# A change to a kernel

A Trainium2 kernel in raw Bass. Each change is traced through the code before it is run; then its result is given, and at the end why.

## The inputs

From the reference program:

~~~python
kernel_name = 'mk_vit_tower_d2_tok_img768_r4_172b73'
~~~

The reference program's inputs, by name, type and shape:

~~~text
x: float32 [128, 3, 64, 64]
L0_tok_ln_gamma: float32 [3840]
L0_tok_ln_beta: float32 [3840]
L0_tok_W: float32 [192, 3840]
L0_tok_b: float32 [192]
L0_attn_w_qkv: float32 [576, 192]
L0_attn_b_qkv: float32 [576]
L0_attn_w_proj: float32 [192, 192]
L0_attn_b_proj: float32 [192]
L0_ffn_gate_w: float32 [192, 4]
L0_ffn_gate_b: float32 [4]
L0_ffn_gate_center: float32 [4]
L0_ffn_w1: float32 [4, 192, 768]
L0_ffn_b1: float32 [4, 768]
L0_ffn_w2: float32 [4, 768, 192]
L0_ffn_b2: float32 [4, 192]
L1_attn_w_key: float32 [512, 192]
L1_attn_w_value: float32 [512, 192]
L1_attn_w_query: float32 [512, 192]
L1_attn_w_gate: float32 [8, 192]
L1_attn_w_out: float32 [192, 512]
L1_ffn_w_fc: float32 [192, 6144]
L1_ffn_w_proj: float32 [6144, 192]
L1_ffn_w_gate: float32 [192, 8]
~~~

## The kernel

This version passes the check below. Parts that the changes do not touch are left out, as marked.

~~~python
from contextlib import ExitStack
import concourse.bass as bass
from concourse import mybir
F32 = mybir.dt.float32
BF16 = mybir.dt.bfloat16
I32 = mybir.dt.int32
I16 = mybir.dt.int16
U32 = mybir.dt.uint32
ALU = mybir.AluOpType
ACT = mybir.ActivationFunctionType
AX = mybir.AxisListType
IMGS, CH, SIDE = 128, 3, 64
# ... lines 13 to 15 left out
TOKS = IMGS * NTOK
DIM = 192
# ... lines 18 to 21 left out
HEADS, HD = 12, 16
K1 = DIM - 128
ROUND = 12582912.0
# ... lines 25 to 33 stand in the diff
UPW = HID + HID // 2
TILES0 = (TOKS + E0 * 127) // 128
TILES1 = (2 * TOKS + E1 * 127) // 128
NH1, DK1 = 8, 64
C_ID, C_TRI, C_ONE = 0, 128, 256
C_PA, C_PB, C_KE, C_KO = 384, 385, 386, 387
C_DEC, C_SEL = 388, 404
C_IOTA = 420
C_TILE = 428
C_P = 468
C_IOTA128 = 471
C_SEG = C_IOTA128 + 128
C_END = C_SEG + E0 * 16 + E1 * 32
AQ_BANKS = (0, 1, 2, 5)
COLS = (-1, 1, 0, 2)
TRIPLES = [(P, b) for b in COLS for P in range(2)]
TOK_ROWS = (0, 3, 1, 2)
SUM_AT = {"y0": 0, "y3": 6, "m2": 2, "y1": 4, "y2": 0}
# ... lines 52 to 65 stand in the diff
          gate0_w, gate0_b, ffn0_a, ffn0_b, ffn0_2, ffn0_b2, lin_q, lin_kT, lin_vT, lin_oT, lin_gT,
          gate1_w, ffn1_a, ffn1_b, ffn1_2, rows0, rows1, made0, made1, out):
    with ExitStack() as ctx:
        def sb(name, shape, dt=F32):
            return ctx.enter_context(nc.sbuf_tensor(name, shape, dt))
        sems = {}
        def sem(name):
            if name not in sems:
                sems[name] = ctx.enter_context(nc.semaphore(name))
            return sems[name]
        cst = sb("cst", [128, C_END])
# ... lines 77 to 80 left out
        arena = sb("arena", [128, 33024])
        stat = sb("stat", [128, 512])
        def view(off, shape, dt=F32, parts=slice(0, 128)):
            words = 1
            for n in shape:
                words *= n
            if dt in (BF16, I16):
                words //= 2
            v = arena[parts, off:off + words]
            if dt != F32:
                v = v.bitcast(dt)
            if len(shape) == 2:
                v = v.rearrange("p (a b) -> p a b", a=shape[0])
            if len(shape) == 3:
                v = v.rearrange("p (a b c) -> p a b c", a=shape[0], b=shape[1])
            if len(shape) == 4:
                v = v.rearrange("p (a b c d) -> p a b c d", a=shape[0], b=shape[1], c=shape[2])
            return v
# ... lines 99 to 105 stand in the diff
        w_un = view(at, [6, DIM]); at += 6 * DIM
        wg = view(at, [NCHUNK, DIM]); at += NCHUNK * DIM
        blkbuf = view(at, [4, 4, BFEAT]); at += 16 * BFEAT
# ... lines 109 to 131 left out
        low = sb("low", [128, 7, DIM])
        identb_sb = sb("identb", [128, 128], BF16)
        pbc = sb("pbc", [128, 2, DIM])
# ... lines 135 to 150 left out
        rt = sb("rt", [128, 1664])
# ... lines 152 to 164 left out
        at = E1 * HCH * DIM
# ... lines 166 to 180 left out
        PT = view(at, [TOKS]); at += TOKS
# ... lines 182 to 203 left out
        def one_hot(F):
            cols = 16 * F["E"] * F["sel"]
            return rt[:, 512:512 + cols // 2].bitcast(BF16)
# ... lines 207 to 215 stand in the diff
        rsum, rmin, rmax = view(24576, [192]), view(24768, [192]), stat[:, 288:480]
        Ee = S.rearrange("p a b -> p (a b)")
        vbd = view(0, [16 * HEADS, 4, 16])
        wx = view(18432, [8 * HEADS, 2, 16])
        wTr = view(26880, [16 * HEADS, 32])
        o1 = view(6144, [16, DIM]); aq = view(9216, [16, DIM], BF16)
        aqT0 = view(10752, [TOKS], BF16); aqT1 = view(11776, [TOKS], BF16)
        pp = view(12800, [16, DIM])
        pq = view(15872, [16, DIM])
        ps = ctx.enter_context(nc.psum_tensor("ps", [128, 8, 512], F32))
        def o_of(tq):
            return half_ps[tq // 2][:, 4 * DIM * (tq % 2):4 * DIM * (tq % 2) + 4 * DIM]
        def turned_to(dst, tq):
            return dst[:, 512 * tq:512 * tq + 512].rearrange("p (t j c) -> p j t c", t=4, j=4)
        def turned_from(src):
            return src.rearrange("p (j t c) -> p j t c", t=4, j=4)
        def o1_of(tq):
            return o1[:, 4 * tq:4 * tq + 4, :].rearrange("p j (h d) -> p h j d", h=HEADS)
        half_ps = [ps[:, b:b + 3, :].rearrange("p a b -> p (a b)") for b in (0, 5)]
        block = ctx.enter_context(nc.Block())
        def sum_ps(name, j):
            return ps[:, SUM_AT[name] + j // 2, DIM * (j % 2):DIM * (j % 2) + DIM]
        def tok_ps(t):
            return sum_ps(f"y{t // GRID}", t % GRID)
# ... lines 240 to 246 stand in the diff
            r = 64 * (i % 2) if stage == 2 else 0
            return xT1[r:r + K1, 512 * i:512 * i + 512]
        def lin_ps(t):
            return ps[:, (6, 7, 0)[t // 2 % 3], DIM * (t % 2):DIM * (t % 2) + DIM]
        def gate_ps(n):
            at = 432 + 16 * n
            E = (E0, E1)[n]
# ... lines 254 to 256 left out
        def qk_ps(n, parts):
            return ps[parts, QK_BANKS[n % 4], :]
        @block.sync
        def _(sp):
# ... lines 261 to 281 left out
            sp.dma_start(cst[:], consts).then_inc(sem("cst_in"), 16)
# ... lines 283 to 286 left out
            for tile, part, row, n in QKV_TILES:
                sp.dma_start(wnat[part:part + n, tile, :], qkv_w[row:row + n, :]).then_inc(sem("wnat_in"), 16)
                col = 128 * tile + part
                sp.dma_start(wT1[K1:K1 + 1, col:col + n], qkv_b[:, row:row + n]).then_inc(sem("bias_in"), 16)
# ... lines 291 to 297 left out
            sp.dma_start(gate_b[:], gate0_w[DIM:DIM + 1, :].to_broadcast([128, E0])).then_inc(sem("gate_in"), 16)
            sp.dma_start(gate_c[:], gate0_b.to_broadcast([128, E0])).then_inc(sem("gate_in"), 16)
# ... lines 300 to 328 left out
            sp.dma_start(b2_all, ffn0_b2.to_broadcast([128, E0 * DIM])).then_inc(sem("b2_in"), 16)
# ... lines 330 to 334 left out
            for dst, src in ((wqn, lin_q), (wkT0, lin_kT[0:128]), (wkT1[0:K1], lin_kT[128:DIM]), (wvT0, lin_vT[0:128]),
                             (wvT1[0:K1], lin_vT[128:DIM]), (woT, lin_oT), (wgT0, lin_gT[0:128]), (wgT1[0:K1], lin_gT[128:DIM])):
                sp.dma_start(dst, src).then_inc(sem("lin_in"), 16)
# ... lines 338 to 348 left out
            def link(ins):
                steps[0] += 1
                ins.then_inc(sem("pool_step"), 1)
                pool.wait_ge(sem("pool_step"), steps[0])
            pool.memset(xT1[K1:128, :], 1.0).then_inc(sem("ones_row"), 1)
            pool.wait_ge(sem("ones_row"), 1)
# ... lines 355 to 376 left out
            pool.wait_ge(sem("o_ps"), 4)
            pool.memset(aqT1[K1:K1 + 3], 1.0).then_inc(sem("ones_row"), 1)
# ... lines 379 to 400 left out
        def _(act):
            steps = [0]
            def link(ins):
                steps[0] += 1
                ins.then_inc(sem("act_step"), 1)
                act.wait_ge(sem("act_step"), steps[0])
# ... lines 407 to 413 left out
            for n, (P, b) in enumerate(TRIPLES + [(None, 0), (None, 1)]):
                if n >= 4:
                    act.wait_ge(sem("beta_added"), n - 3)
                for c in range(3):
                    src, col = (w_un[:, 3 * b + c, :], 54 + 3 * b + c) if P is None else (w_sh[:, w_chunk(P, b) + c, :], 30 + w_chunk(P, b) + c)
# ... lines 419 to 421 left out
            act.activation(tok_bc[:], ps[:, 4:6, 0:DIM], ACT.Copy).then_inc(sem("tok_bc_ready"), 1)
# ... lines 423 to 426 left out
            def all_norms(n):
                act.wait_ge(sem("near_xn"), 5 + 2 * n)
                for i in range(4):
                    for t in range(4 * i, 4 * i + 4):
                        ins = act.activation(xn[:, t, :], h[:, t, :], ACT.Identity, bias=stat[:, 480 + t:481 + t], scale=stat[:, 464 + t:465 + t])
# ... lines 432 to 435 left out
            def turned(n):
                i = TOK_ROWS[n]
                act.wait_ge(sem("xT_ps"), n + 1)
                for x, rws, off in ((xT0, slice(0, 128), 0), (xT1, slice(0, K1), 1)):
                    if n < 3 or off == 0:
                        act.activation(of_row(x[rws], i), ps[rws, TURN_AT[i] + off, :].rearrange("p (j b) -> p b j", j=4),
                                       ACT.Copy).then_inc(sem(f"xT{off}_ready"), 1)
# ... lines 443 to 447 left out
            for t in range(5):
                ins = act.activation(wnat[:, t, :], wnat[:, t, :], ACT.Copy, scale=stat[:, 80 + t:81 + t])
            ins.then_inc(sem("wfq_ready"), 1)
            act.wait_ge(sem("wT_ps"), 1)
            act.activation(wT0[:, 0:512], ps[:, 6, :], ACT.Copy)
            act.activation(wT0[:, 512:576], ps[:, 7, 0:64], ACT.Copy)
            act.activation(wT1[0:K1, 0:512], ps[0:K1, 2, :], ACT.Copy)
            act.activation(wT1[0:K1, 512:576], ps[0:K1, 3, 0:64], ACT.Copy).then_inc(sem("wT_ready"), 1)
            def transposed(stage):
                for i in range(4):
                    bank = turn_bank(stage, i)
                    act.wait_ge(sem("xT_ps"), 4 * stage + i + 1)
# ... lines 460 to 475 stand in the diff
                    act.wait_ge(sem("qkv_ps"), n + 1)
                    act.activation(v_sb[:, 2 * (n - 12):2 * (n - 12) + 2, :],
                                   ps[:, V_BANKS[n - 12], 0:2 * DIM].rearrange("p (a b) -> p a b", a=2),
# ... lines 479 to 488 stand in the diff
            first_norms(2)
            for mt in range(3):
                queries(1, mt)
            turned(2)
# ... lines 493 to 504 stand in the diff
                    act.activation(wrow[:, c, x, :], ones[0:96, :], ACT.Copy, scale=stat[0:96, col:col + 1])
            act.wait_ge(sem("gate_in"), 96)
            for n in range(2):
                act.activation(gate_neg[n][0][:], gate_w0[n][:], ACT.Copy, scale=-1 / DIM)
                ins = act.activation(gate_neg[n][1][:], gate_w1[n][0:K1], ACT.Copy, scale=-1 / DIM)
            ins.then_inc(sem("wproj_ready"), 1)
            act.wait_ge(sem("scalars"), 1)
            part_of = [(slice(1536 * x, 1536 * x + 1536), slice(96 * x, 96 * x + 96)) for x in range(2)]
            Sh = Ee[:, 1536:3072]
            link(act.activation(Sh, Sh, ACT.Identity, bias=stat[:, 10:11], scale=stat[:, 504:505]))
            act.activation(dist[:, 1536:3072], Sh, ACT.Relu, bias=stat[:, 505:506]).then_inc(sem("lev_act"), 1)
            act.wait_ge(sem("lev_act"), 1)
            v_rows = v_sb.rearrange("p t (h d) -> p (t h) d", h=HEADS)
            def on_diagonal(j, part):
                act.wait_ge(sem("r_ready"), 1)
                b = part_of[part][1]
                act.activation(vbd[:, b, j, :], v_rows[:, b], ACT.Copy, scale=stat[:, 244 + j:245 + j]).then_inc(sem("v_act"), 1)
            def powers(part):
                act.wait_ge(sem("q_ready"), part + 1)
                act.activation(half_ps[part].bitcast(I32), nq[:, part_of[part][0]], ACT.Copy,
                               scale=8388608.0, bias=157.0 * 8388608.0).then_inc(sem("power_ready"), 1)
            def squares(part):
                c = part_of[part][0]
                act.wait_ge(sem("r_ready"), part + 2)
                act.activation(Ee[:, c], dist[:, c], ACT.Square, scale=-1.0, bias=stat[:, 506:507]).then_inc(sem("power_ready"), 1)
            def guess(part):
                act.wait_ge(sem("exp_int"), part + 1)
                link(act.activation(half_ps[part], Ee[:, part_of[part][0]], ACT.Ln, scale=2.0 ** -30))
                act.activation(half_ps[part], half_ps[part], ACT.Exp, scale=-1.0).then_inc(sem("guess"), 1)
            def thirds(part):
                act.wait_ge(sem("ratio"), part + 1)
                c = part_of[part][0]
                act.activation(Ee[:, c], Ee[:, c].bitcast(I32), ACT.Copy, scale=4 / 3).then_inc(sem("thirds"), 1)
            values(4, 6)
            powers(0)
            squares(0)
            values(6, 8)
            act.wait_ge(sem("v_act"), 8)
# ... lines 543 to 554 left out
            act.wait_ge(sem("wp_ps"), 1)
            for n in range(2):
                g0, g1 = gate_ps(n)
# ... lines 558 to 563 stand in the diff
                                     bias=stat[:, 10:11], scale=stat[:, 504:505])
            link(ins)
            act.activation(aq[:, 8:16].rearrange("p a b -> p (a b)"), o1[:, 8:16].rearrange("p a b -> p (a b)"), ACT.Relu,
                           bias=stat[:, 505:506]).then_inc(sem("aq_act"), 1)
            for tq in range(4):
                act.wait_ge(sem("aqT_ps"), tq + 1)
                act.activation(turned_to(aqT1[0:K1], tq), turned_from(ps[0:K1, 6 + tq % 2, :].bitcast(BF16)[:, 0:512]),
                               ACT.Copy).then_inc(sem("aq_act"), 1)
            act.wait_ge(sem("scalars"), 3)
            half = pp[:, 8:16].rearrange("p a b -> p (a b)")
            link(act.activation(half, half, ACT.Identity, bias=stat[:, 10:11], scale=stat[:, 7:8]))
            link(act.activation(half, half, ACT.Relu, bias=stat[:, 14:15], scale=-1.0))
            act.activation(half, half, ACT.Identity, bias=stat[:, 9:10], scale=-1.0).then_inc(sem("pp_act"), 1)
            def hot_rows(F):
                hot = in_tile(F)
                act.wait_ge(sem("hot"), F["n"] + 1)
                act.activation(hot[:, :, 1, :], hot[:, :, 0, :], ACT.Copy, scale=cst[:, C_P:C_P + 1]).then_inc(sem("hot_rows"), 1)
# ... lines 581 to 621 left out
            act.activation(stat[:, 501:502], stat[:, 500:501], ACT.Exp, scale=-1.0).then_inc(sem("gate_exp"), 1)
# ... lines 623 to 630 left out
        def _(pe):
# ... lines 632 to 634 left out
            def transposes(i):
# ... lines 636 to 644 left out
                for j in range(4):
                    mm = pe.transpose(ps[0:K1, bank + 1, 128 * j:128 * j + 128], xn[:, 4 * row + j, 128:DIM], ident)
                mm.then_inc(sem("xT_ps"), 1)
            def turn_rows(stage, i, ready):
# ... lines 649 to 655 left out
                for j in range(4):
                    mm = pe.transpose(ps[0:K1, bank + 1, 128 * j:128 * j + 128], h[:, 4 * i + j, 128:DIM], ident)
                mm.then_inc(sem("xT_ps"), 1)
            def logits(F, i):
# ... lines 660 to 665 left out
                for t in range(4 * i, 4 * i + 4):
                    cols = slice(128 * t, 128 * t + 128)
                    pe.matmul(lg[:, t, :], xT0[:, cols], gate_w0[n][:], start=True, stop=False, skip_group_check=True)
                    mm = pe.matmul(lg[:, t, :], xT1[:, cols], gate_w1[n][:], start=False, stop=True, skip_group_check=True)
                if i == 3:
                    mm.then_inc(sem("lg_ps"), 1)
            def spread(n, bank, turn_bank):
                pe.wait_ge(sem("mm_ready"), n + 1)
# ... lines 674 to 680 left out
            def part(name, j, strip, rows, w, b, c):
                left[name, j] -= 1
                mm = pe.matmul(sum_ps(name, j), xs[rows, strip, 2 * j + b, 128 * c:128 * c + 128], w[rows],
# ... lines 684 to 700 left out
            def turned_weights(c, kw):
                for t in range(5):
                    nr = 128 if t < 4 else 64
                    o = ps[0:kw.stop - kw.start, 6 - 4 * c + t // 4, 128 * (t % 4):128 * (t % 4) + nr]
                    mm = pe.transpose(o, wnat[0:nr, t, kw], ident[0:nr, 0:nr])
                return mm
            for n, (name, strip, P) in enumerate((("y0", 1, 1), ("y3", 3, 0), ("m2", 2, 2), ("y1", 1, 0), ("y2", 3, 1))):
# ... lines 708 to 715 left out
                for b in COLS:
# ... lines 717 to 730 left out
                    if (name, b) == ("y2", 2):
# ... lines 732 to 734 left out
                        turned_weights(0, slice(0, 128))
                    for c, j in columns(b):
                        w = w_row[:, 3 * (b + 1) + c, :] if P == 2 else w_of(P, b, c)
                        mm = part(name, j, strip, slice(0, 128), w, b, c)
                mm.then_inc(sem("tok_ps"), 1)
            pe.wait_ge(sem("m2_out"), 1)
            turned_weights(1, slice(128, DIM)).then_inc(sem("wT_ps"), 1)
            pe.wait_ge(sem("wT_ready"), 1)
# ... lines 743 to 756 stand in the diff
                    pe.matmul(qk_ps(n, slice(0, 128)), wT0[:, w], of_row(xT0, QK_ROWS[g]), start=True, stop=False)
                    pe.matmul(qk_ps(n, slice(0, 128)), wT1[:, w], of_row(xT1[0:K1 + 1], QK_ROWS[g]), start=False,
# ... lines 759 to 766 stand in the diff
                        pe.matmul(o, xT0[:, cols], wT0[:, 384:576], start=True, stop=False)
                        mm = pe.matmul(o, xT1[0:K1 + 1, cols], wT1[:, 384:576], start=False, stop=True)
                    mm.then_inc(sem("qkv_ps"), 1)
# ... lines 770 to 791 stand in the diff
            transposes(2)
# ... lines 793 to 804 stand in the diff
            psb = [ps[:, b, :].bitcast(BF16) for b in range(8)]
            identb = identb_sb[:]
            for c in range(2):
                pe.transpose(psb[3][:, 96 * c:96 * c + 96], wp_bf[:, c, 0:128], identb[0:96, 0:96])
                pe.transpose(psb[3][0:K1, DIM + 96 * c:DIM + 96 * c + 96], wp_bf[:, c, 128:DIM], identb[0:96, 0:96])
            for c in range(2):
                for n, o in enumerate((ps[:, 4, 0:DIM], ps[:, 4, DIM:2 * DIM], ps[:, 3, DIM:2 * DIM])):
                    pe.matmul(o[:, 96 * c:96 * c + 96], wrow[:, c, n, :], ident[0:96, 0:96], start=True, stop=True)
            for n in range(2):
                for x, (o, rows, w) in enumerate(zip(gate_ps(n), (128, K1), (gate_w0[n], gate_w1[n]))):
                    pe.matmul(o, ident[0:rows, 0:rows], w[0:rows], start=True, stop=False, skip_group_check=True)
                    pe.matmul(o, ones[:, 0:rows], gate_neg[n][0][:], start=False, stop=False, skip_group_check=True)
                    pe.matmul(o, ones[0:K1, 0:rows], gate_neg[n][1][:], start=False, stop=True, skip_group_check=True)
            pe.transpose(ps[:, 4, 400:400 + E0 * HCH], b1_rows[:], ident[0:E0 * HCH, 0:E0 * HCH]).then_inc(sem("wp_ps"), 1)
            pe.wait_ge(sem("v_act"), 8)
            for tq in range(4):
                pe.wait_ge(sem("wTr_ready"), tq + 1)
                pe.wait_ge(sem("v_act"), 12 if tq < 2 else 16)
                o = o_of(tq)
# ... lines 824 to 830 stand in the diff
            spread(1, 4, 3)
            pe.wait_ge(sem("aq_ready"), 1)
            pe.wait_ge(sem("aq_act"), 1)
            for tq in range(4):
                for j in range(4):
                    pe.transpose(psb[AQ_BANKS[tq]][:, 128 * j:128 * j + 128], aq[:, 4 * tq + j, 0:128], identb)
                if tq >= 2:
                    pe.wait_ge(sem("aq_act"), tq)
                for j in range(4):
                    mm = pe.transpose(psb[6 + tq % 2][0:K1, 128 * j:128 * j + 128], aq[:, 4 * tq + j, 128:DIM], identb)
                mm.then_inc(sem("aqT_ps"), 1)
            pe.wait_ge(sem("aqT_ready"), 4)
            pe.wait_ge(sem("aq_act"), 5)
            pe.wait_ge(sem("ones_row"), 2)
# ... lines 845 to 847 left out
            for t in range(NTOK):
                o = ps[:, t // 2, DIM * (t % 2):DIM * (t % 2) + DIM]
                pe.matmul(o, a0[:, :, t], wpT0[:], start=True, stop=False)
                mm = pe.matmul(o, a1[:, :, t], wpT1[:], start=False, stop=True)
                if t % 2:
                    mm.then_inc(sem("p_ps"), 1)
            spread(2, 6, 7)
            def router(F):
                n, E = F["n"], F["E"]
                pe.wait_ge(sem("chosen"), n + 1)
                cols = E * 16 * F["sel"]
                pe.matmul(ps[:, 6, 0:cols], ones_bf[:], one_hot(F), start=True, stop=True)
                pe.matmul(ps[:, 5, 0:cols], below_bf[:], one_hot(F), start=True, stop=True).then_inc(sem("rank_ps"), 1)
                pe.wait_ge(sem("hot"), n + 1)
                pe.wait_ge(sem("hot_rows"), n + 1)
                for c in range(16 * F["sel"]):
                    if c % 4 == 0:
                        pe.wait_ge(sem("placed"), 4 * n + c // 4 + 1)
                    mm = pe.matmul(ps[:, 7, 0:2 * F["tiles"]], place[:, c, :], in_tile(F)[:, c].rearrange("p a k -> p (a k)"),
                                   start=(c == 0), stop=(c == 16 * F["sel"] - 1))
                mm.then_inc(sem("inverse_ps"), 1)
            def experts(F):
                n, N, rows = F["n"], F["tiles"], F["rows"]
# ... lines 871 to 882 left out
                def rest(u):
                    for c in range(3):
                        cols = slice(128 * c, 128 * c + 128)
                        w = w_up[:, u, HID + 128 * c:HID + 128 * c + 128]
                        m0 = pe.matmul(ps[:, up_bank(u, 0), cols], w[0:64], sT[0:64, u, 128:256], start=False, stop=True,
                                       skip_group_check=True)
                        m1 = pe.matmul(ps[:, up_bank(u, 1), cols], w[64:128], sT[64:128, u, 128:256], start=False, stop=True,
                                       skip_group_check=True)
# ... lines 891 to 894 left out
                def down(k, u, e2):
# ... lines 896 to 898 left out
                    for c in range(HCH):
                        mm = pe.matmul(ps[:, result_bank(k, N), 0:DIM], hT[:, u % 2, 128 * c:128 * c + 128], F["w2"][:, bass.ds(e2 + DIM * c, DIM)],
                                       start=(c == 0), stop=(c == HCH - 1))
                    mm.then_inc(sem(f"b_ps{n}"), 1)
# ... lines 903 to 960 left out
            for bank, w0, w1 in ((4, wkT0, wkT1), (5, wvT0, wvT1)):
                for c in range(4):
                    o = ps[:, bank, 128 * c:128 * c + NTOK]
                    pe.matmul(o, w0[:, 128 * c:128 * c + 128], first0, start=True, stop=False)
                    mm = pe.matmul(o, w1[:, 128 * c:128 * c + 128], first1, start=False, stop=True)
                mm.then_inc(sem("lin_kv"), 1)
# ... lines 967 to 970 left out
            for cols, rws, bank in ((slice(0, 128), slice(0, 128), 0), (slice(128, DIM), slice(0, K1), 1)):
                for c in range(4):
                    mm = pe.matmul(ps[rws, bank, 128 * c:128 * c + 32], wqn[:, c, cols], k0bd[:, c, :], start=True, stop=True,
                                   skip_group_check=True)
            mm.then_inc(sem("lin_ab"), 1)
            pe.wait_ge(sem("lin_bd"), 2)
            for c in range(4):
                mm = pe.matmul(ps[32 * c:32 * c + 32, 7, 0:DIM], v0bd[:, c, :], woT[:, c, :], start=True, stop=True)
            mm.then_inc(sem("lin_ab"), 1)
# ... lines 980 to 988 left out
            def out_products(i):
                pe.wait_ge(sem("lin_p"), i + 1)
                for t in range(4 * i, 4 * i + 4):
                    if t >= 6 and t % 2 == 0:
                        pe.wait_ge(sem("h_row"), 6 + t // 2 - 2)
                    mm = pe.matmul(lin_ps(t), PT[:, 128 * t:128 * t + 128], Bo, start=True, stop=True)
                    if t % 2:
                        mm.then_inc(sem("lin_o"), 1)
# ... lines 997 to 1012 left out
        def _(dve):
            steps = [0]
            def link(ins):
                steps[0] += 1
                ins.then_inc(sem("dve_step"), 1)
                dve.wait_ge(sem("dve_step"), steps[0])
# ... lines 1019 to 1062 left out
            for n, (P, b) in enumerate(TRIPLES):
# ... lines 1064 to 1066 left out
                rows = slice(64, 128) if P == 0 else slice(0, 64)
# ... lines 1068 to 1114 left out
            def attention_weights():
# ... lines 1116 to 1138 left out
                link(dve.tensor_scalar(w, w, ROUND, ROUND, ALU.add, ALU.subtract))
# ... lines 1140 to 1143 left out
            def projection_rows():
# ... lines 1145 to 1147 left out
                dve.tensor_reduce(stat[0:96, 96:98], wp_bf[:], AX.X, ALU.add)
                dve.tensor_tensor(stat[0:96, 98:100], proj_b_col[:], wiv[0:96, 5:7], ALU.mult)
                link(dve.tensor_copy(identb_sb[:], ident))
                dve.memset(stat[:, 10:11], ROUND).then_inc(sem("wrow_in"), 1)
# ... lines 1152 to 1163 left out
            def less(n, strip):
                dve.wait_ge(sem("tok_ps"), n + 1)
                dve.wait_ge(sem("x_in2"), 16)
# ... lines 1167 to 1172 stand in the diff
            less(0, 1)
            token_row(0)
            less(1, 3)
# ... lines 1176 to 1185 left out
                    ins = dve.scalar_tensor_tensor(h[:, t, :], sum_ps("m2", j), y[:, t:t + 1], h[:, t, :], ALU.mult, ALU.add)
            ins.then_inc(sem("m2_out"), 1)
            dve.wait_ge(sem("m2_out"), 1)
# ... lines 1189 to 1201 stand in the diff
            i = TOK_ROWS[3]
# ... lines 1203 to 1209 stand in the diff
            dve.wait_ge(sem("cst_in"), 16)
            dve.tensor_copy(iota_bf[:], cst[:, C_IOTA128:C_IOTA128 + 128])
            dve.tensor_copy(below_bf[:], cst[:, C_TRI:C_TRI + 128])
            dve.tensor_copy(ones_bf[:], ones)
            link(dve.tensor_scalar(stat[:, 268:270], cst[:, C_TILE:C_TILE + 2], K1 + 1.0, cst[:, C_P:C_P + 1], ALU.add, ALU.is_le))
            dve.tensor_scalar(stat[:, 268:270], stat[:, 268:270], -1.0, None, ALU.mult)
            dve.tensor_scalar(stat[:, 510:512].bitcast(I32), cst[:, C_PA:C_PA + 2], 2139095040.0, None, ALU.mult)
            link(dve.tensor_scalar(stat[:, 248:253], cst[:, C_TILE:C_TILE + 5], 32.0, cst[:, C_P:C_P + 1], ALU.mult, ALU.is_le))
            dve.tensor_tensor(stat[:, 264:268], stat[:, 248:252], stat[:, 249:253], ALU.subtract)
# ... lines 1219 to 1239 stand in the diff
                dve.wait_ge(sem("mm_ps"), n + 1)
                link(dve.tensor_copy(stat[:, 12:14], ps[:, bank, 384:386]))
                link(dve.tensor_tensor(stat[:, 6:7], stat[:, 12:13], stat[:, 13:14], ALU.add))
                link(dve.tensor_scalar(stat[:, 6:7], stat[:, 6:7], 1 / 15, FQ_EPS, ALU.mult, ALU.max))
                link(dve.reciprocal(stat[:, 7:8], stat[:, 6:7]))
                link(dve.tensor_scalar(stat[:, 8:9], stat[:, 13:14], stat[:, 7:8], ROUND, ALU.mult, ALU.add))
                if n < 2:
                    dve.tensor_scalar(ninv, stat[:, 7:8], -1.0, None, ALU.mult)
                    dve.tensor_scalar(stat[:, 505:506], stat[:, 8:9], -1.0, 15.0, ALU.mult, ALU.add).then_inc(sem("scalars"), 1)
                else:
                    link(dve.tensor_scalar(stat[:, 9:10], stat[:, 8:9], -1.0, ROUND + 15, ALU.mult, ALU.add))
                    dve.tensor_scalar(stat[:, 14:15], stat[:, 9:10], ROUND, None, ALU.add).then_inc(sem("scalars"), 1)
                dve.wait_ge(sem("scalars"), n + 1)
            ninv, from_top, b_half, k_sq = (stat[:, x:x + 1] for x in range(504, 508))
            level_scalars(0, rmax, 4, 0, 1)
            scale, inv, shift = stat[:, 6:7], stat[:, 7:8], stat[:, 9:10]
# ... lines 1256 to 1258 left out
            link(dve.tensor_tensor(stat[:, 284:285], scale, scale, ALU.mult))
            link(dve.reciprocal(stat[:, 285:286], stat[:, 284:285]))
            link(dve.tensor_scalar(raw[:, 2:3], stat[:, 285:286], 1.0 / 0.35815147, None, ALU.mult))
            link(dve.tensor_scalar(fl, raw, ROUND, ROUND, ALU.add, ALU.subtract))
            link(dve.tensor_tensor(gt, fl, raw, ALU.is_gt))
            link(dve.tensor_tensor(fl, fl, gt, ALU.subtract))
# ... lines 1265 to 1275 left out
            def rows(ap):
                return ap.rearrange("p (a b) -> p a b", b=16)
            part_of = [(slice(1536 * x, 1536 * x + 1536), slice(96 * x, 96 * x + 96)) for x in range(2)]
# ... lines 1279 to 1287 left out
            def exponentials(part):
                c, b = part_of[part]
                dve.wait_ge(sem("power_ready"), 2 * part + 2)
                dve.scalar_tensor_tensor(Ee[:, c], Ee[:, c], k_sq, half_ps[part], ALU.add, ALU.mult).then_inc(sem("exp_int"), 1)
# ... lines 1292 to 1300 left out
            def weights(part):
                R = rows(Ee[:, part_of[part][0]])
# ... lines 1303 to 1309 left out
                for tq in range(2):
                    quarter = slice(48 * tq, 48 * tq + 48)
                    at = 96 * part + 48 * tq
                    dve.transpose(flat(wTr[:, at:at + 48, :]),
                                  wx[:, quarter].rearrange("p a b c -> p (a b c)")).then_inc(sem("wTr_ready"), 1)
            link(dve.tensor_scalar(rmin, rmax, ninv, ROUND, ALU.mult, ALU.add))
            dve.tensor_scalar(rmin, rmin, from_top, 0.0, ALU.add, ALU.max)
            link(dve.tensor_scalar(Ee[:, 0:1536], Ee[:, 0:1536], ninv, ROUND, ALU.mult, ALU.add))
            link(dve.tensor_scalar(dist[:, 0:1536], Ee[:, 0:1536], from_top, 0.0, ALU.add, ALU.max))
# ... lines 1319 to 1325 left out
            weights(0)
            weights(1)
            for part in range(2):
# ... lines 1329 to 1338 stand in the diff
            r3 = slice(K1, K1 + 3)
            row, top = pbc[r3, 1, :], low[r3, 0, 0:96].bitcast(BF16)
            dve.wait_ge(sem("wp_ps"), 1)
            link(dve.tensor_scalar(stat[:, 14:15], from_top, -1.0, ROUND, ALU.mult, ALU.subtract))
            link(dve.tensor_scalar(row, ps[r3, 4, DIM:2 * DIM], stat[r3, 14:15], None, ALU.mult))
            dve.tensor_copy(wpT0[:], ps[:, 3, :].bitcast(BF16)[:, 0:DIM])
            link(dve.scalar_tensor_tensor(row, ps[r3, 3, DIM:2 * DIM], ninv[r3], row, ALU.mult, ALU.add))
# ... lines 1346 to 1351 left out
            dve.tensor_scalar(pbc[:, 0, :], ps[:, 4, 0:DIM], scale, -1.0, ALU.mult, ALU.mult).then_inc(sem("wp_ready"), 1)
            for tq in range(4):
                dve.wait_ge(sem("aqT_ps"), tq + 1)
                dve.tensor_copy(turned_to(aqT0, tq), turned_from(ps[:, AQ_BANKS[tq], :].bitcast(BF16)[:, 0:512])
                                ).then_inc(sem("aqT_ready"), 1)
# ... lines 1357 to 1371 stand in the diff
                    link(dve.tensor_scalar(half, half, inv, ROUND, ALU.mult, ALU.add))
                    link(dve.tensor_scalar(half, half, stat[:, 14:15], ROUND, ALU.min, ALU.subtract))
# ... lines 1374 to 1376 left out
                dve.scalar_tensor_tensor(hs, half, scale, hs, ALU.mult, ALU.add).then_inc(sem("h_row"), 1)
                dve.wait_ge(sem("h_row"), c + 1)
                ins = ln_stats(4 * c, 4 + 12 * c)
            def choose(oh, p, most, ge, idx, E):
                iota = cst[:, C_IOTA:C_IOTA + E].unsqueeze(1).to_broadcast([128, NTOK, E])
                link(dve.tensor_reduce(most, p, AX.X, ALU.max))
                link(dve.tensor_tensor(ge, p, most.unsqueeze(2).to_broadcast([128, NTOK, E]), ALU.is_ge))
                link(dve.scalar_tensor_tensor(ge, ge, -8.0, iota, ALU.mult, ALU.add))
                link(dve.tensor_reduce(idx, ge, AX.X, ALU.min))
                return dve.scalar_tensor_tensor(oh, iota, 8.0, idx.unsqueeze(2).to_broadcast([128, NTOK, E]),
                                                ALU.subtract, ALU.is_equal)
            def route(F):
                n, E, sel, N = F["n"], F["E"], F["sel"], F["tiles"]
                cols, per = E * 16 * sel, 16 * sel
                lg = rt[:, 0:16 * E].rearrange("p (t e) -> p t e", e=E)
                ge = rt[:, 256:256 + 16 * E].rearrange("p (t e) -> p t e", e=E)
                a16, b16, c16, d16 = (rt[:, 384 + 16 * x:400 + 16 * x] for x in range(4))
# ... lines 1394 to 1396 left out
                link(dve.tensor_tensor(lg, lg_of(n, E), stat[:, 464:480].unsqueeze(2).to_broadcast([128, NTOK, E]), ALU.mult))
                if n == 0:
                    link(dve.tensor_tensor(lg, lg, gate_b[:].unsqueeze(1).to_broadcast([128, NTOK, E]), ALU.add))
# ... lines 1400 to 1405 left out
                if n:
                    dve.tensor_tensor(d16, c16, a16, ALU.subtract).then_inc(sem("soft_in"), 1)
# ... lines 1408 to 1428 left out
                dve.tensor_tensor(hot[:, :, 0, :], cst[:, C_TILE:C_TILE + N].unsqueeze(1).to_broadcast(wide),
                                  tile.unsqueeze(2).to_broadcast(wide), ALU.is_equal).then_inc(sem("hot"), 1)
# ... lines 1431 to 1437 left out
                col, row, g = (rt[:, 256 + 40 * x:256 + 40 * x + N] for x in range(3))
# ... lines 1439 to 1507 left out
            dve.tensor_tensor(wqn, wqn, mean.unsqueeze(2).to_broadcast([128, 4, DIM]), ALU.add).then_inc(sem("lin_set"), 1)
# ... lines 1509 to 1525 left out
            for n in range(2):
                r = slice(64 * n, 64 * n + 64)
                def odd(x):
# ... lines 1529 to 1544 left out
            dve.tensor_reduce(stat[:, 500:501], ltmp[:, 0:16], AX.X, ALU.add).then_inc(sem("gate_logit"), 1)
# ... lines 1546 to 1647 left out
def kernel(**inputs):
# ... lines 1649 to 1652 left out
    args = {n: nc.dram_tensor(n, a.shape, F32, kind="ExternalInput").ap() for n, a in arrays.items()}
    args["out"] = nc.dram_tensor("out", (IMGS, NTOK, DIM), F32, kind="ExternalOutput").ap()
    for n, tiles in enumerate((TILES0, TILES1)):
        args[f"rows{n}"] = nc.dram_tensor(f"rows{n}", (TOKS, DIM), F32).ap()
        args[f"made{n}"] = nc.dram_tensor(f"made{n}", ((n + 1) * TOKS + 128 * tiles, DIM), F32).ap()
# ... lines 1658 to 1660 left out
~~~

## The check

Each version is built for the chip and then run in the instruction-level simulator with its race detector on. The run must end, and the outputs must be finite and agree with the reference within bounds. A version can fail by a data race, a semaphore race, a deadlock, NaN or inf, wrong values, a read of memory that it has not written, or a refusal by the build. The simulator fills memory that was never written with NaN and refuses most reads of bytes that still belong to an earlier tile.

## Change 1, to the kernel above

~~~diff
--- before.py
+++ after.py
@@ -25,9 +25,6 @@
 BIASES = 9
 LN_EPS = 1e-5
 FQ_EPS = 1.1920929e-07
-BANK_HEADS = [[0, 1, 8, 9], [2, 3, 10, 11], [4, 5], [6, 7]]
-HEAD_AT = [0, 4, 8, 10]
-SLOT_OF = {h: HEAD_AT[r] + s for r in range(4) for s, h in enumerate(BANK_HEADS[r])}
 E0, E1 = 4, 8
 HID = 768
 HCH = HID // 128
@@ -52,14 +49,13 @@
 TURN_AT = {0: 6, 3: 6, 1: 4, 2: 0}
 QK_ROWS = (0, 3, 1, 2)
 QK_BANKS = (6, 7, 2, 3)
-V_BANKS = (4, 5, 2, 3, 5, 6, 7, 4)
+QK_PARTS = ((0, 1, 2), (0, 1, 2), (0, 1, 2), (2, 1, 0))
+V_BANKS = (3, 7, 2, 3, 5, 6, 7, 4)
 QKV_TILES = ((0, 0, 0, 128), (1, 0, 192, 128), (2, 0, 128, 64), (2, 64, 320, 64), (3, 0, 384, 128), (4, 0, 512, 64))
 def inner(b):
     return b in (0, 1)
-def qk_act_done(n):
-    return sum(m < 6 or m % 3 != 1 for m in range(n + 1))
 def qk_dve_done(n):
-    return sum(m % 3 == 2 or (m >= 6 and m % 3 == 1) for m in range(n + 1))
+    return sum(3 * g + parts.index(2) <= n for g, parts in enumerate(QK_PARTS))
 def w_chunk(P, b):
     return 12 * P + 3 * (b + 1)
 def build(nc, x_strips, x_blocks, tok_w, tok_w_un, tok_gb, tok_b, consts, qkv_w, qkv_b, proj_w, proj_b,
@@ -99,7 +95,7 @@
         ident = cst[:, C_ID:C_ID + 128]
         ones = cst[:, C_ONE:C_ONE + 128]
         mask_a, mask_b = cst[:, C_PA:C_PA + 1], cst[:, C_PB:C_PB + 1]
-        mask_ke, mask_ko = cst[:, C_KE:C_KE + 1], cst[:, C_KO:C_KO + 1]
+        key_mask = [stat[:, 216 + x:217 + x] for x in range(4)]
         at = 0
         xs = view(at, [4, NB, CH * 128]); at += 4 * NB * CH * 128
         w_sh = view(at, [NCHUNK, DIM]); at += NCHUNK * DIM
@@ -207,9 +203,9 @@
         def at_least(eng, s, value):
             if not isinstance(value, int) or value > 0:
                 eng.wait_ge(s, value)
-        kk0 = view(0, [64, 64]); kk1 = view(4096, [64, 64])
+        kk0 = view(0, [64, 128]); kk1 = view(26880, [32, 128])
         q0 = view(8192, [TOKS]); q1 = view(10240, [TOKS])
-        S = view(12288, [16, HEADS * 16])
+        S = view(12288, [16, HEADS * 16]); S_odd = view(18432, [16, HEADS * 16])
         v_sb = view(15360, [16, DIM])
         dist = view(21504, [3072], BF16)
         nq = view(23040, [3072], I16)
@@ -240,7 +236,9 @@
         def of_row(x, i):
             return x.rearrange("p (b t) -> p b t", t=NTOK)[:, :, 4 * i:4 * i + 4]
         def of_keys(kk, which, i):
-            return kk.rearrange("p a (s m t) -> p a s m t", s=2, m=2)[:, :, which, :, 4 * i:4 * i + 4]
+            return kk.rearrange("p x (s a t) -> p x s a t", s=4, a=2)[:, :, which, :, 4 * i:4 * i + 4]
+        def of_pairs(ap, odd):
+            return ap.rearrange("p (x o a t) -> p x o a t", o=2, a=2, t=ap.shape[1] // IMGS)[:, :, odd]
         def turn_bank(stage, i):
             return 2 * (i % 2) + (2 if stage == 3 else 0)
         def xT1_half(stage, i):
@@ -460,16 +458,19 @@
                     act.activation(xT0[:, 512 * i:512 * i + 512], ps[:, bank, :], ACT.Copy).then_inc(sem("xT0_ready"), 1)
                     act.activation(xT1_half(stage, i), ps[0:K1, bank + 1, :], ACT.Copy).then_inc(sem("xT1_ready"), 1)
             def queries(g, mt):
-                n, i = 3 * g + mt, QK_ROWS[g]
+                n, i = 3 * g + QK_PARTS[g].index(mt), QK_ROWS[g]
                 act.wait_ge(sem("qkv_ps"), n + 1)
                 parts = slice(0, 64) if mt == 2 else slice(0, 128)
                 src = qk_ps(n, parts)
-                if mt == 1:
-                    src = src.rearrange("p (a m t) -> p a m t", m=2, t=4)
-                    act.activation(of_keys(kk0, 0, i), src, ACT.Copy, scale=mask_ke)
-                    ins = act.activation(of_keys(kk0, 1, i), src, ACT.Copy, scale=mask_ko)
+                if mt == 0:
+                    ins = act.activation(of_row(q0, i), src.rearrange("p (b t) -> p b t", t=4), ACT.Copy)
+                elif mt == 1:
+                    for x in range(4):
+                        ins = act.activation(of_keys(kk0, x, i), src.rearrange("p (x a t) -> p x a t", a=2, t=4), ACT.Copy,
+                                             scale=key_mask[x])
                 else:
-                    ins = act.activation(of_row((q1 if mt else q0)[parts], i), src.rearrange("p (b t) -> p b t", t=4), ACT.Copy)
+                    for odd in range(2):
+                        ins = act.activation(of_pairs(q1[64 * odd:64 * odd + 64], odd)[:, :, :, 4 * i:4 * i + 4], of_pairs(src, odd), ACT.Copy)
                 ins.then_inc(sem("qk_act"), 1)
             def values(start, end):
                 for n in range(12 + start, 12 + end):
@@ -479,10 +480,9 @@
                                    ACT.Copy, scale=0.5).then_inc(sem("v_act"), 1)
             def scores(g):
                 act.wait_ge(sem("s_ps"), g + 1)
-                for r in range(4):
-                    w = 16 * len(BANK_HEADS[r])
-                    ins = act.activation(S[:, 4 * g:4 * g + 4, 16 * HEAD_AT[r]:16 * HEAD_AT[r] + w],
-                                         ps[:, 4 * (g % 2) + r, 0:4 * w].rearrange("p (t c) -> p t c", t=4), ACT.Copy, scale=mask_a)
+                src = ps[:, 4 * (g % 2):4 * (g % 2) + 3, :].rearrange("p r (a t c) -> p a t r c", a=2, t=4)
+                for odd, (dst, mask) in enumerate(((S, mask_a), (S_odd, mask_b))):
+                    ins = act.activation(dst[:, 4 * g:4 * g + 4, :].rearrange("p t (r c) -> p t r c", r=3), src[:, odd], ACT.Copy, scale=mask)
                 ins.then_inc(sem("s_act"), 1)
             for mt in range(3):
                 queries(0, mt)
@@ -493,12 +493,11 @@
             first_norms(3)
             turned(3)
             for g in (2, 3):
-                queries(g, 0)
-                queries(g, 2)
-            values(0, 2)
+                for mt in QK_PARTS[g]:
+                    queries(g, mt)
             for g in range(4):
                 scores(g)
-            values(2, 4)
+            values(0, 4)
             act.wait_ge(sem("wrow_in"), 1)
             for c in range(2):
                 for x, col in ((0, 69 + 16 + c), (1, 96 + c), (2, 98 + c)):
@@ -558,6 +557,8 @@
                 act.activation(gate_w0[n][:], g0, ACT.Copy)
                 ins = act.activation(gate_w1[n][0:K1], g1, ACT.Copy)
             ins.then_inc(sem("gate_out"), 1)
+            act.wait_ge(sem("o_read"), 1)
+            act.activation(Ee[:, part_of[0][0]], half_ps[0], ACT.Copy).then_inc(sem("o_copied"), 1)
             act.wait_ge(sem("scalars"), 2)
             for tq in range(2, 4):
                 ins = act.activation(o1_of(tq), o_of(tq).rearrange("p (h j d) -> p h j d", h=HEADS, j=4), ACT.Identity,
@@ -743,14 +744,14 @@
             pe.wait_ge(sem("bias_in"), 16 * BIASES)
             pe.wait_ge(sem("ones_row"), 1)
             def qk_free(n):
-                pe.wait_ge(sem("qk_act"), qk_act_done(n))
+                pe.wait_ge(sem("qk_act"), n + 1)
                 if qk_dve_done(n):
                     pe.wait_ge(sem("k_dve"), qk_dve_done(n))
             def qk(g):
                 pe.wait_ge(sem("xT0_ready"), g + 1)
                 pe.wait_ge(sem("xT1_ready"), g + 1)
-                for mt in range(3):
-                    n = 3 * g + mt
+                for at, mt in enumerate(QK_PARTS[g]):
+                    n = 3 * g + at
                     if n >= 4:
                         qk_free(n - 4)
                     w = slice(128 * mt, 128 * mt + 128)
@@ -759,8 +760,10 @@
                               stop=True).then_inc(sem("qkv_ps"), 1)
             def values(start, end):
                 for n in range(start, end):
+                    if n in (3, 6):
+                        pe.wait_ge(sem("v_act"), n // 3)
                     if n >= 2:
-                        pe.wait_ge(sem("s_dve"), 3 if n < 4 else 4)
+                        pe.wait_ge(sem("s_act"), 3 if n < 4 else 4)
                     for u in range(2):
                         cols = slice(128 * (2 * n + u), 128 * (2 * n + u) + 128)
                         o = ps[:, V_BANKS[n], DIM * u:DIM * u + DIM]
@@ -770,22 +773,16 @@
             def scores(g):
                 if g == 0:
                     qk_free(11)
-                if g == 1:
-                    pe.wait_ge(sem("v_act"), 2)
                 if g >= 2:
-                    pe.wait_ge(sem("s_dve"), g - 1)
+                    pe.wait_ge(sem("s_act"), g - 1)
                 for tl in range(4):
                     for j in range(4):
                         col = 128 * (4 * g + tl) + 32 * j
-                        for chunk in range(2):
-                            for r in range(4 if chunk == 0 else 2):
-                                rows = slice(32 * r, 32 * r + 32)
-                                nh = len(BANK_HEADS[r])
-                                o = ps[32 * j:32 * j + 32, 4 * (g % 2) + r, 0:128 * nh].rearrange(
-                                    "p (a t s m) -> p a t s m", a=2, t=4, s=nh)[:, :, tl, 2 * chunk:2 * chunk + 2, :]
-                                mm = pe.matmul(o.rearrange("p a s m -> p s a m"), (q1 if chunk else q0)[rows, col:col + 32],
-                                               (kk1 if chunk else kk0)[rows, col // 32, :].rearrange("p (s a m) -> p s a m", s=2, a=2),
-                                               start=True, stop=True, skip_group_check=True)
+                        low, high, own = slice(0, 64), slice(64, 128), slice(64 * (j % 2), 64 * (j % 2) + 64)
+                        for r, (rows, q, k) in enumerate(((low, q0, kk0[:, col // 32]), (high, q0, kk0[:, col // 32]), (own, q1, kk1[:, col // 64]))):
+                            o = ps[32 * j:32 * j + 32, 4 * (g % 2) + r, :].rearrange("p (a t s m) -> p a t s m", a=2, t=4, s=4)[:, :, tl]
+                            mm = pe.matmul(o.rearrange("p a s m -> p s a m"), q[rows, col:col + 32],
+                                           k[rows].rearrange("p (s a m) -> p s a m", s=4, a=2), start=True, stop=True, skip_group_check=True)
                 mm.then_inc(sem("s_ps"), 1)
             qk(0)
             qk(1)
@@ -793,12 +790,11 @@
             transposes(3)
             qk(2)
             qk(3)
-            values(0, 2)
             for g in range(4):
                 scores(g)
-            values(2, 4)
+            values(0, 3)
             spread(0, 0, 1)
-            values(4, 8)
+            values(3, 8)
             pe.wait_ge(sem("wproj_ready"), 1)
             pe.wait_ge(sem("s_dve"), 4)
             pe.wait_ge(sem("v_act"), 8)
@@ -824,7 +820,7 @@
                 for hd in range(HEADS):
                     for tt in range(4):
                         T = 4 * tq + tt
-                        mm = pe.matmul(o[32 * tt:32 * tt + 32, 64 * hd:64 * hd + 64], wTr[:, T * HEADS + SLOT_OF[hd], :],
+                        mm = pe.matmul(o[32 * tt:32 * tt + 32, 64 * hd:64 * hd + 64], wTr[:, T * HEADS + hd, :],
                                        vbd[:, T * HEADS + hd].rearrange("p j d -> p (j d)"), start=True, stop=True, skip_group_check=True)
                 mm.then_inc(sem("o_ps"), 1)
             pe.wait_ge(sem("gate_out"), 1)
@@ -1167,6 +1163,11 @@
                 for odd in (1, 0):
                     dve.tensor_tensor(xs[:, strip, odd::2], xs[:, strip, odd::2], xs[:, 2, odd::2],
                                       ALU.subtract).then_inc(sem("x_less"), 1)
+            above, group = rt[:, 0:9], rt[:, 16:24]
+            link(dve.tensor_scalar(above, cst[:, C_TILE:C_TILE + 9], 16.0, cst[:, C_P:C_P + 1], ALU.mult, ALU.is_le))
+            link(dve.tensor_tensor(group, above[:, 0:8], above[:, 1:9], ALU.subtract))
+            link(dve.tensor_tensor(stat[:, 216:220], group[:, 0:4], group[:, 4:8], ALU.add))
+            link(dve.tensor_scalar(stat[:, 216:220], stat[:, 216:220], HD ** -0.5, None, ALU.mult))
             dve.wait_ge(sem("tok_bc_ready"), 1)
             affine(0)
             affine(3)
@@ -1189,13 +1190,14 @@
             token_row(2)
             token_row(3)
             def keys(g, mt):
-                n, i = 3 * g + mt, QK_ROWS[g]
+                n, i = 3 * g + QK_PARTS[g].index(mt), QK_ROWS[g]
                 dve.wait_ge(sem("qkv_ps"), n + 1)
                 parts = slice(64 * (mt - 1), 128)
-                src = qk_ps(n, parts).rearrange("p (a m t) -> p a m t", m=2, t=4)
-                kk = kk1[0:64] if mt == 2 else kk0
-                dve.tensor_scalar(of_keys(kk, 0, i), src, mask_ke[parts], None, ALU.mult)
-                dve.tensor_scalar(of_keys(kk, 1, i), src, mask_ko[parts], None, ALU.mult).then_inc(sem("k_dve"), 1)
+                src = qk_ps(n, parts)
+                for odd in range(2):
+                    for x in range(4):
+                        ins = dve.tensor_scalar(of_keys(kk1[64 * odd:64 * odd + 64], x, i), of_pairs(src, odd), key_mask[x][parts], None, ALU.mult)
+                ins.then_inc(sem("k_dve"), 1)
             keys(0, 2)
             keys(1, 2)
             dve.wait_ge(sem("xT_ps"), 4)
@@ -1203,7 +1205,6 @@
             dve.tensor_copy(of_row(xT1[0:K1], i), ps[0:K1, TURN_AT[i] + 1, :].rearrange("p (j b) -> p b j", j=4)
                             ).then_inc(sem("xT1_ready"), 1)
             for g in (2, 3):
-                keys(g, 1)
                 keys(g, 2)
             dve.wait_ge(sem("gate_in"), 96)
             dve.tensor_tensor(gate_b[:], gate_b[:], gate_c[:], ALU.subtract)
@@ -1219,21 +1220,21 @@
             projection_rows()
             def scores(g):
                 dve.wait_ge(sem("s_act"), g + 1)
-                for r in range(4):
-                    w = 16 * len(BANK_HEADS[r])
-                    sv = S[:, 4 * g:4 * g + 4, 16 * HEAD_AT[r]:16 * HEAD_AT[r] + w]
-                    ins = dve.scalar_tensor_tensor(
-                        sv, ps[:, 4 * (g % 2) + r, 4 * w:8 * w].rearrange("p (t c) -> p t c", t=4), mask_b, sv, ALU.mult, ALU.add)
-                ins.then_inc(sem("s_dve"), 1)
+                quarter = slice(768 * g, 768 * g + 768)
+                even, odd = (x.rearrange("p t c -> p (t c)")[:, quarter] for x in (S, S_odd))
+                dve.tensor_tensor_reduce(even, even, odd, 1.0, 3e38, ALU.add, ALU.min,
+                                         stat[:, 256 + g:257 + g]).then_inc(sem("s_dve"), 1)
                 dve.wait_ge(sem("s_dve"), g + 1)
-                dve.tensor_reduce(rmax[:, 48 * g:48 * g + 48], S[:, 4 * g:4 * g + 4, :].rearrange("p t (s m) -> p (t s) m", m=16),
-                                  AX.X, ALU.max)
-                link(dve.tensor_reduce(stat[:, 256 + g:257 + g], S[:, 4 * g:4 * g + 4, :], AX.XY, ALU.min, negate=True))
+                ins = dve.tensor_reduce(rmax[:, 48 * g:48 * g + 48], S[:, 4 * g:4 * g + 4, :].rearrange("p t (s m) -> p (t s) m", m=16),
+                                        AX.X, ALU.max)
+                if g == 3:
+                    link(ins)
             for g in range(4):
                 scores(g)
             def level_scalars(n, tops, cols, bank, turn_bank):
                 dve.tensor_reduce(stat[:, 0:1], tops, AX.X, ALU.max)
-                dve.tensor_reduce(stat[:, 1:2], stat[:, 256:256 + cols], AX.X, ALU.max).then_inc(sem("mm_ready"), 1)
+                dve.tensor_reduce(stat[:, 1:2], stat[:, 256:256 + cols], AX.X, ALU.max if n else ALU.min,
+                                  negate=(n == 0)).then_inc(sem("mm_ready"), 1)
                 dve.wait_ge(sem("mmT_ps"), n + 1)
                 link(dve.tensor_reduce(stat[0:2, 2:3], ps[0:2, turn_bank, 384:512], AX.X, ALU.max))
                 dve.tensor_scalar(stat[0:2, 4:6], ident[0:2, 0:2], stat[0:2, 2:3], None, ALU.mult).then_inc(sem("mm_diag"), 1)
@@ -1329,10 +1330,12 @@
                 dve.wait_ge(sem("o_ps"), 2 * part + 2)
                 dve.tensor_reduce(stat[:, 240 + part:241 + part], half_ps[part], AX.X, ALU.max)
                 ins = dve.tensor_reduce(stat[:, 256 + part:257 + part], half_ps[part], AX.X, ALU.min, negate=True)
-            link(ins)
+                ins.then_inc(sem("o_read"), 1)
+            dve.wait_ge(sem("o_read"), 2)
             level_scalars(1, stat[:, 240:242], 2, 4, 3)
+            dve.wait_ge(sem("o_copied"), 1)
             for tq in range(2):
-                ins = dve.tensor_scalar(o1_of(tq), o_of(tq).rearrange("p (h j d) -> p h j d", h=HEADS, j=4), ninv, ROUND, ALU.mult, ALU.add)
+                ins = dve.tensor_scalar(o1_of(tq), Ee[:, 768 * tq:768 * tq + 768].rearrange("p (h j d) -> p h j d", h=HEADS, j=4), ninv, ROUND, ALU.mult, ALU.add)
             link(ins)
             dve.tensor_scalar(flat(aq[:, 0:8]), flat(o1[:, 0:8]), from_top, 0.0, ALU.add, ALU.max).then_inc(sem("aq_ready"), 1)
             dve.wait_ge(sem("gate_out"), 1)
@@ -1357,15 +1360,15 @@
             dve.wait_ge(sem("wp_ready"), 1)
             for b in range(8):
                 dve.wait_ge(sem("p_ps"), b + 1)
-                ins = dve.tensor_tensor(pp[:, 2 * b:2 * b + 2, :], ps[:, b, 0:2 * DIM].rearrange("p (a c) -> p a c", a=2),
-                                        pbc[:, 0:1, :].to_broadcast([128, 2, DIM]), ALU.mult)
-                if b % 2:
+                ins = dve.tensor_tensor_reduce(pp[:, 2 * b:2 * b + 2, :], ps[:, b, 0:2 * DIM].rearrange("p (a c) -> p a c", a=2),
+                                               pbc[:, 0:1, :].to_broadcast([128, 2, DIM]), 1.0, -3e38, ALU.mult, ALU.max,
+                                               stat[:, 232 + b:233 + b])
+                if b in (4, 7):
                     link(ins)
-                    four = pp[:, 2 * b - 2:2 * b + 2, :]
-                    dve.tensor_reduce(stat[:, 240 + b // 2:241 + b // 2], four, AX.XY, ALU.max)
-                    ins = dve.tensor_reduce(stat[:, 256 + b // 2:257 + b // 2], four, AX.XY, ALU.min, negate=True)
+                    part = (pp[:, 0:10], pp[:, 10:16])[b // 7]
+                    ins = dve.tensor_reduce(stat[:, 256 + b // 7:257 + b // 7], part, AX.XY, ALU.min, negate=True)
             link(ins)
-            level_scalars(2, stat[:, 240:244], 4, 6, 7)
+            level_scalars(2, stat[:, 232:240], 2, 6, 7)
             for c in range(2):
                 half = flat(pp[:, 8 * c:8 * c + 8])
                 if c == 0:
~~~

### Trace

1. Hunks in order.
- Constants: `BANK_HEADS`, `SLOT_OF` and `qk_act_done` go. `QK_PARTS` arrives, `V_BANKS` starts (3, 7), `qk_dve_done` is recounted.
- `key_mask` = stat 216:220 replaces `mask_ke`/`mask_ko`.
- `kk0` becomes [64,128] at 0, `kk1` [32,128] at 26880. `S_odd` is added at 18432. `of_keys` and `of_pairs` use new layouts.
- ACT: `queries`, `scores` and `values` order change, and a copy of `half_ps[0]` into Ee is added (`o_copied`).
- PE: `qk`, `values` and `scores` waits, banks and operands change. wTr is indexed by `hd`.
- DVE: masks are built in rt and stat. `keys`, `scores`, `level_scalars`, the o reduction (`o_read`) and the pp reduction change.

2. Arena extents. kk0 is 64*128 = 8192 words, 0..8192, and q0 starts at 8192. kk1 is 4096 words, 26880..30976, below 33024. S_odd is 3072 words, 18432..21504, and dist starts at 21504. v_sb ends at 18432. rmin ends at 24960. wTr and wx share bytes with kk1 and S_odd, but `weights` comes after DVE has used all scores, which implies that PE finished with kk1. The early tenants of 26880 (the omitted buffers) cannot be totalled.

3. Masks. `above[x]` is 16x <= p for x = 0..8, and `group` picks p in [16x, 16x+16). Adding group x+4 gives (p//16)%4 == x, scaled by 0.25. Each step is linked. C_TILE+9 = 437 stays below 468. Who orders the constant DMA before this DVE read? The printed `dve.wait_ge(sem("cst_in"), 16)` comes much later, and `tok_bc_ready` comes only right after these reads. The older `keys` read cst masks ahead of that wait too, but behind `qkv_ps`, which descends from PE transposes with `ident`. The new read has no such printed predecessor. DVE lines 1019 to 1062 and 1064 to 1114, which hold its earlier waits, are left out. This remains open, neither shown ordered nor shown racing.

4. ACT reading `key_mask`: `queries(0,1)` needs `qkv_ps` 2. That needs `xT0_ready`, normalised rows, and the DVE work that follows the masks in program order. The mask's final `link` closes it.

5. Query and key shapes. For mt 2, src is [64,512]. `of_pairs` has t = 4 and x = 32, giving [64,32,2,4]. The destination q1 half has t = 16, sliced to 4, so the shapes match. ACT reads PSUM partitions 0..63 and DVE reads 64..127 of the same bank. These are different quadrants, which the Trainium skill's PSUM page measures as clean. kk0 gives [128,64,2,4] on both sides. kk1 halves give [64,32,2,4]; the mask slice starts at 64 like the input, and its period of 64 rows suits both halves.

6. QK counts. n runs 0,1,2 / 3,4,5 / 6,7,8 and then 9 (mt 2), 10 (mt 1), 11 (mt 0). ACT increments `qk_act` once for each, in that order, so n+1 is right. The DVE part sits at n = 2, 5, 8, 9. `qk_dve_done` gives 0 at n=1, 1 at n=2, 2 at n=5, 3 at n=8, 4 at n=9 and 11. DVE runs `keys` four times. For n=4, `qk_free(0)` frees bank 6. For n=11, `qk_free(7)` frees bank 3. `scores(0)` waits for 12 and 4, so both are reachable.

7. Score products. col//32 is the image pair; its parity is j%2, since 4*(4g+tl) is even. Odd pairs of q1 are written to partitions 64..127, matching `own`; kk1's index col//64 is pair//2. First trip g=0, tl=0, j=0: pair 0, rows 0:64 of q1. j=1: pair 1, rows 64:128, kk1 index 0. Last g=3, tl=3, j=3: col 2016, pair 63, kk1 index 31. Rows 0:64 of q0 carry heads 0..3, 64:128 heads 4..7, q1 heads 8..11, so the head order equals `hd` and dropping `SLOT_OF` is right. Each bank gets a(2), t(4), s(4), m(16) = 512 columns, and all four quadrants are written.

8. Can two row tiles collide in one bank? r=0 always uses row half 0, and r=1 always half 64. r=2 alternates with j, but quadrant j always uses the same half. The measured collision is between different row tiles in the same bank and quadrant, so that case is not met. AWS's whole-bank wording is stricter: j=0 and j=1 of bank 2 use different row halves as well as different column tiles. A small doubt stays. No score matmul accumulates, so clearing `has_written` bits does no harm.

9. Bank reuse. Scores use 0..2 or 4..6, and only ACT now reads them. `scores(2)` waits for `s_act` 1 and `scores(3)` for 2. Value n=0 uses bank 3 and n=1 bank 7, both freed by `qk_free(11)`. n=2 uses bank 2 after `s_act` 3. n=3 uses bank 3 after `v_act` 1. n=4 and n=5 use 5 and 6 after `s_act` 4. n=6 uses 7 after `v_act` 2. n=7 uses 4. `spread(0,0,1)` follows `mm_ready`, hence all scores. ACT's `values(0,4)` waits for PE past that spread, but DVE's level scalars need nothing later from ACT, so there is no cycle.

10. Score merge. ACT's `src[:, odd]` is [128,4,3,64], equal to the S slice. DVE waits for `s_act`, then `tensor_tensor_reduce` adds 768 SBUF columns, both inputs starting at partition 0, with min into stat 256+g. The wait on `s_dve` covers that output before rmax reads S. The final rmax is linked before `level_scalars`. Min with negate yields the old negated minimum. All four `s_dve` increments remain for PE.

11. The o copy. Part 0's second reduction gives `o_read` 1, and ACT then reads banks 0..2 while DVE reads 5..7. DVE's weights pass over Ee is already finished. `gate_out` is incremented before ACT waits, and DVE's part loop needs only `o_ps`, so no cycle forms. DVE waits for `o_copied` before reading Ee; 768*tq matches 4*192 columns. PE overwrites bank 0 only after `aq_ready`, which follows `o_copied`. pp at 12800 overlaps Ee but is written later, after `p_ps`.

12. The pp reduction. It takes one PSUM input and one SBUF broadcast. Maxima go to 232..239, all eight read by `level_scalars(2, ...)`. At b=4 the minimum covers tokens 0..9; at b=7, 4 groups no longer apply and tokens 10..15 are covered. That gives two columns, 256 and 257, with the last instruction linked. Max is used for n=2, correct for negated minima. Any other holders of 216..220 and 232..239 lie in omitted lines, while 240, 241 and 244..247 stay clear.

13. Weighing. Counts, banks, head order and reductions all close. The riskiest new accesses are the early DVE read of cst, whose ordering is not printed, and kk1 at 26880. For kk1, keys are written after `qkv_ps` and kk1's last use precedes wTr, which closes the later side. A data race on cst is the leading alternative. The printed lines establish no fault, so a pass is the forecast.

Verdict before the run: it passes the check (chance of passing: 73 in 100).

### Result

The version failed with a data race.

~~~text
RaceCondition: Single-core race (core 0)
WRITE(arena) without proper synchronization with prior op WRITE(arena) which is Pool instruction #33, but this WRITE is only synchronized with Pool instructions through #32.
Prior Instruction I-1322 :  PL Memset wait:S[o_ps]>=4 out=[dt.bfloat16@arena_set+4250624:[[66048, 3], [1, 2048]]] mode=Const constant=16256  update:S[ones_row]++1
Current Instruction I-2016 : ACT Activation wait:S[o_read]>=1 out=[dt.float32@arena_set+12288:[[33024, 128], [1, 1536]]] in=[dt.float32@ps_set:[[4096, 128], [1, 1536]], 0, 1, 0] func=ActivationFunctionType.Copy  update:S[o_copied]++1
~~~

## Trying a fix

The message sets ACT's copy of `half_ps[0]` into `Ee` (current) against Pool's `memset` of `aqT1[K1:K1 + 3]` (prior). `Ee[:, part_of[0][0]]` covers arena words 12288 to 13824 on 128 partitions. `aqT1` starts at 11776 and holds 2048 bf16 values, so it ends at 12800; the memset covers partitions 64 to 66. The overlap is words 12288 to 12800 there. The memset waits only for `o_ps` 4 and the new copy only for `o_read` 1, so either may land first. A memset before DVE reads `Ee` spoils the copied values; one before the copy loses its ones. Waiting for `o_copied` alone would leave the read exposed. The memset must follow DVE's read: `aq_ready` comes after that read's `link`, and DVE waited for `o_copied` before it.

~~~diff
--- before.py
+++ after.py
@@ -374,4 +374,5 @@
                 pool.tensor_tensor(s[:, 0, :], s[:, 0, :], s[:, 2, :], ALU.add).then_inc(sem("w_sums"), 1)
             pool.wait_ge(sem("o_ps"), 4)
+            pool.wait_ge(sem("aq_ready"), 1)
             pool.memset(aqT1[K1:K1 + 3], 1.0).then_inc(sem("ones_row"), 1)
             def exchange(F):
~~~

The chain copy, `o_copied`, DVE read, `link`, `aq_ready`, memset orders both the write and the read. PE still waits for `ones_row` 2 before it uses the rows, and `aq_ready` needs nothing printed that follows the memset, so no cycle appears. `aq_ready` rises once and is only waited for. The remaining risk is a second race hidden by this one, likely in the early `cst` read or in left-out tenants of `stat` or the arena. Chance of passing: 82 in 100.

The patched version passed the check.

The run confirms that `aq_ready` before the memset ends the race, with right values and no deadlock; the patched version was not run on a chip. The patch cures the fault and keeps the whole change. It gives up the overlap of this memset, and of any Pool work behind it, with DVE's part 1 reductions and quantising. Copying to `Ee[:, 1536:3072]`, from word 13824, would avoid `aqT1`; that was not run.

## Why change 1 failed

Engines synchronise only through semaphores, as the Trainium skill's architecture page says, so two writers of shared bytes need a chain of waits between them. Here the writers also carry different values, so the chain has to take in the reader of the first ones. Before the change DVE read the first o values straight from PSUM, and no printed line used the view `Ee` after `o_ps`; a memset behind `o_ps` 4 alone was enough.

A chip could be harmed. Memset first: the copy wipes half of each row of ones that PE later needs. Copy first: a memset before DVE's read corrupts the copied values. Only a memset after that read is harmless, the order that the patched version enforces.

The trace in hindsight. Step 11 went wrong. It closed the new write with "DVE's weights pass over Ee is already finished", which covers only the earlier users of those bytes. The next tenants were not listed in full: it named `pp` at 12800 as a later one and missed `aqT1`, which ends at that very word.

Searching for writers of `aqT1` finds the Pool memset behind `o_ps` 4. A third engine was thus active between the o products and the transposes, and no step visited it.

Step 13 was false where it said that the printed lines establish no fault: the memset, its wait and the new copy are all printed. It ranked the early `cst` read as the leading race. The patched version keeps that read unchanged and passes, and the message does not concern it. The bank and semaphore counts of steps 6 and 9 recount correctly.

To carry over. When a change parks data in an arena range whose old tenant is dead, list every view that overlaps the range in words and partitions, next tenants included, and find each of their reads and writes on every engine, Pool memsets among them.
